# A change to a kernel

A Trainium2 kernel in raw Bass. Each change is traced through the code before it is run; then its result is given, and at the end why.

## The inputs

From the reference program:

~~~python
kernel_name = 'mk_cond_seq_d4_seqx_r4_8a67de'
~~~

The reference program's inputs, by name, type and shape:

~~~text
x: float32 [128, 64, 256]
itok_B_0_15: int32 [128]
itok_B_34_63: int32 [128]
fside_Bx16xSxS_0: float32 [128, 16, 64, 64]
condB_theta: float32 [128]
condB_phi: float32 [128]
condB_safetyscore: float32 [128]
mask_Bx1xSxS_bk0: bool [128, 1, 64, 64]
L0_cond_down_W: float32 [64, 256]
L0_cond_down_b: float32 [64]
L0_cond_up_W: float32 [256, 64]
L0_cond_up_b: float32 [256]
L0_cond_expert_W: float32 [16, 64, 64]
L0_cond_expert_b: float32 [16, 64]
L0_cond_domain_emb: float32 [16, 64]
L0_cond_ln_gamma: float32 [256]
L0_cond_ln_beta: float32 [256]
L1_cond_W_ada: float32 [256, 512]
L1_cond_b_ada: float32 [512]
L1_cond_Wq: float32 [256, 256]
L1_cond_bq: float32 [256]
L1_cond_Wk: float32 [256, 256]
L1_cond_bk: float32 [256]
L1_cond_Wv: float32 [256, 256]
L1_cond_bv: float32 [256]
L1_cond_Wo: float32 [256, 256]
L1_cond_bo: float32 [256]
L1_cond_W1: float32 [256, 1024]
L1_cond_b1: float32 [1024]
L1_cond_W2: float32 [1024, 256]
L1_cond_b2: float32 [256]
L1_cond_g2: float32 [256]
L1_cond_beta2: float32 [256]
L3_cond_U: float32 [256, 32]
L3_cond_V: float32 [256, 32]
L3_cond_safety_bias: float32 [256]
L3_cond_gate_w1: float32 [64, 256]
L3_cond_gate_b1: float32 [64]
L3_cond_gate_w2: float32 [1, 64]
L3_cond_gate_b2: float32 [1]
L3_cond_resp_w: float32 [256, 32]
L3_cond_resp_b: float32 [256]
~~~

## The kernel

This version passes the check below. Parts that the changes do not touch are left out, as marked.

~~~python
from contextlib import ExitStack
import numpy as np
import concourse.bass as bass
from concourse import mybir
ALU = mybir.AluOpType
ACT = mybir.ActivationFunctionType
AX = mybir.AxisListType.X
F32 = mybir.dt.float32
BF16 = mybir.dt.bfloat16
I32 = mybir.dt.int32
U8 = mybir.dt.uint8
P = 128
B, S, D = 128, 64, 256
H, DH = 16, 16
# ... lines 15 to 17 left out
R = 32
KC = D // P
FC = F // P
TILE_B = P // S
NT = B // TILE_B
ST = 4
NST = NT // ST
STB = ST * TILE_B
N = ST * P
SLOTS = 4
GRP = 4
VW = DH + 1
# ... lines 30 to 34 left out
COLS = {}
# ... lines 36 to 39 left out
    COLS[_name] = slice(_at, _at + _n)
    _at += _n
NCOL = _at
class Done:
    def __init__(self, sem, steps):
        self.sem, self.steps, self.per, self.next = sem, steps, len(steps), 0
    def at(self, step, rnd):
        return rnd * self.per + (self.steps.index(step) + 1)
    def step(self, step):
        assert self.steps[self.next % self.per] == step, (step, self.steps[self.next % self.per])
        self.next += 1
        return self.sem, 1
def tiles(*names, n=ST):
    return [f"{name}{i}" for i in range(n) for name in names]
def build(nc, a, out):
    ctx = ExitStack()
    with ctx:
        def sb(name, shape, dt=F32):
            return ctx.enter_context(nc.sbuf_tensor(name, shape, dt))
        def sem(name):
            return ctx.enter_context(nc.semaphore(name))
        ps_s = ctx.enter_context(nc.psum_tensor("ps_s", [P, 2, 512], F32))
        ps_o = ctx.enter_context(nc.psum_tensor("ps_o", [P, 2, 512], F32))
        ps_l = ctx.enter_context(nc.psum_tensor("ps_l", [P, 4, 512], F32))
        wq, wk, wv, wo = (sb(n, [P, KC, D]) for n in ("wq", "wk", "wv", "wo"))
        w1 = sb("w1", [P, KC, F])
        w2 = sb("w2", [P, FC, D])
        wdown = sb("wdown", [P, KC, A])
        wup = sb("wup", [P, D])
        gate_w1 = sb("gate_w1", [P, KC, A])
        resp = sb("resp", [R + 2, D])
        basis_p = sb("basis_p", [P, KC, R])
        cols = sb("cols", [P, NCOL])
        rows = sb("rows", [P, 3, D])
# ... lines 74 to 84 left out
        rot_c = sb("rot_c", [P, NT, 4])
        rot_s = sb("rot_s", [P, NT, 4])
        modh = sb("modh", [P, NT])
# ... lines 88 to 96 stand in the diff
        basis_t = gs.enter_context(nc.sbuf_tensor("basis_t", [P, KC, D], F32))
        basis_r = gs.enter_context(nc.sbuf_tensor("basis_r", [P, KC, R], F32))
        gmask = gs.enter_context(nc.sbuf_tensor("gmask", [2 * R, P], F32))
        rmod = gs.enter_context(nc.sbuf_tensor("rmod", [2 * R, 1], F32))
        cnt = gs.enter_context(nc.sbuf_tensor("cnt", [2 * R, 1], F32))
        halfs = gs.enter_context(nc.sbuf_tensor("halfs", [2 * R, 1], F32))
        gseps = gs.enter_context(nc.sbuf_tensor("gseps", [2 * R, 1], F32))
        scr = ExitStack()
        with scr, nc.Block() as block:
            def tmp(name, shape, dt=F32):
                return scr.enter_context(nc.sbuf_tensor(name, shape, dt))
            loaded = scr.enter_context(nc.semaphore("loaded"))
            made = scr.enter_context(nc.semaphore("made"))
            dchain = scr.enter_context(nc.semaphore("dchain"))
            pchain = scr.enter_context(nc.semaphore("pchain"))
            achain = scr.enter_context(nc.semaphore("achain"))
            tchain = scr.enter_context(nc.semaphore("tchain"))
            wada = tmp("wada", [P, KC, 2 * D])
# ... lines 115 to 145 left out
            def _(sp):
                for dst, src in loads:
                    sp.dma_start(dst, src).then_inc(loaded, 16)
            @block.gpsimd
            def _(pool):
                n = [0]
                def link(ins):
                    n[0] += 1
                    ins.then_inc(pchain, 1)
                    pool.wait_ge(pchain, n[0])
# ... lines 156 to 162 left out
                link(nc.gpsimd.memset(gmask[0:R, 0:R], 1.0))
                link(nc.gpsimd.memset(gmask[R:2 * R, R:2 * R], 1.0))
                link(nc.gpsimd.iota(rmod[0:R, :], pattern=[[0, 1]], base=0, channel_multiplier=1,
                                    allow_small_or_imprecise_dtypes=True))
                link(nc.gpsimd.iota(rmod[R:2 * R, :], pattern=[[0, 1]], base=0, channel_multiplier=1,
# ... lines 168 to 173 left out
                                    allow_small_or_imprecise_dtypes=True))
                link(nc.gpsimd.memset(cnt[:], 0.0))
                link(nc.gpsimd.memset(neghalf[:], -0.5))
# ... lines 177 to 182 stand in the diff
                pe.wait_ge(made, 1)
                pe.wait_ge(dchain, D_EMB)
                for m in range(2 * KC):
                    for k in range(KC):
                        last = nc.tensor.matmul(ps_l[:, 0, m * B:(m + 1) * B], wada[:, k, m * P:(m + 1) * P], emb[:, k, :],
                                                start=(k == 0), stop=(k == KC - 1))
                last.then_inc(tchain, 1)
                hot = erf_[:].rearrange("e t (j h) -> e t j h", h=TILE_B)
                for h in range(TILE_B):
                    for t in range(2):
                        last = nc.tensor.matmul(ps_l[h * A:(h + 1) * A, 1, 0:NT], etab[:, t, :], hot[:, t, :, h],
# ... lines 194 to 204 left out
            def _(dve):
                n = [0]
                def link(ins):
                    n[0] += 1
                    ins.then_inc(dchain, 1)
                    dve.wait_ge(dchain, n[0])
# ... lines 211 to 252 left out
                link(v.tensor_scalar(half_b1[:], cols[:, COLS["b1"]], 0.5, None, ALU.mult))
                link(v.tensor_scalar(half_gb2[:], cols[:, COLS["gate_b2"]], 0.5, None, ALU.mult))
                link(v.tensor_scalar(cols[:, COLS["bq"]], cols[:, COLS["bq"]], 0.25, None, ALU.mult))
                dve.wait_ge(tchain, 2)
                for k in range(KC):
                    link(v.tensor_scalar(scale1[:, k, :], ps_l[:, 0, k * B:(k + 1) * B],
                                         cols[:, COLS["b_scale"].start + k:COLS["b_scale"].start + k + 1], 1.0, ALU.add, ALU.add))
                    link(v.tensor_scalar(shift[:, k, :], ps_l[:, 0, (KC + k) * B:(KC + k + 1) * B],
                                         cols[:, COLS["b_shift"].start + k:COLS["b_shift"].start + k + 1], None, ALU.add))
                link(v.tensor_copy(bias_e[:], ps_l[:, 1, 0:NT]))
        with gs, ExitStack() as scr, nc.Block() as block:
            sel_e = scr.enter_context(nc.sbuf_tensor("sel_e", [2 * R, 1], F32))
            later = scr.enter_context(nc.sbuf_tensor("later", [2 * R, 1], F32))
            sel = scr.enter_context(nc.sbuf_tensor("sel", [2 * R, 2, P], F32))
            sq = scr.enter_context(nc.sbuf_tensor("sq", [2 * R, D], F32))
            pr = scr.enter_context(nc.sbuf_tensor("pr", [2 * R, D], F32))
            g = scr.enter_context(nc.sbuf_tensor("g", [2 * R, 12], F32))
            gs_row = scr.enter_context(nc.semaphore("gs_row"))
            gs_go = scr.enter_context(nc.semaphore("gs_go"))
            gs_sq = scr.enter_context(nc.semaphore("gs_sq"))
            gs_norm = scr.enter_context(nc.semaphore("gs_norm"))
            gs_dve = scr.enter_context(nc.semaphore("gs_dve"))
            gs_mm = scr.enter_context(nc.semaphore("gs_mm"))
            gs_end = scr.enter_context(nc.semaphore("gs_end"))
# ... lines 277 to 282 stand in the diff
            dn_mm = scr.enter_context(nc.semaphore("dn_mm"))
# ... lines 284 to 295 stand in the diff
                    pe.wait_ge(gs_go, i + 1)
                    nc.tensor.matmul(ps_o[:, 1, 0:D], sel[:, q, :], uv[:], start=True, stop=True).then_inc(gs_row, 1)
                    nc.tensor.matmul(ps_o[:, 0, 0:D], sel[:, q, :], uv[:], start=True, stop=True).then_inc(gs_row, 1)
                with pe.Fori(0, NST // 2) as t:
                    for b in range(2):
                        s = t * 2 + b
                        rows_out(s * GSS, 0)
                        pe.wait_ge(x_in[b], (t + 1) * 16)
                        for k in range(KC):
                            for i in range(ST):
                                last = nc.tensor.transpose(ps_s[:, k, i * P:(i + 1) * P] if b == 0 else ps_l[:, 2 + k, i * P:(i + 1) * P],
# ... lines 307 to 310 left out
                        pe.wait_ge(dn_act, t * 2 + 1)
                        ps = ps_l[:, b]
                        for h in range(TILE_B):
                            for k in range(KC):
                                xv = xta[:, b, k].rearrange("p (i h q) -> p i h q", i=ST, h=TILE_B)
# ... lines 316 to 333 left out
            def _(dve):
                v = nc.vector
                def pick(q, base):
                    v.tensor_scalar(sel_e[:], rmod[:], cnt[:], None, ALU.is_equal).then_inc(gs_dve, 1)
                    dve.wait_ge(gs_dve, base + 1)
                    v.tensor_scalar(sel[:, q, :], gmask[:], sel_e[:], None, ALU.mult).then_inc(gs_dve, 1)
                pick(0, 0)
                dve.wait_ge(gs_dve, 2)
                v.tensor_scalar(sel_e[:], sel_e[:], 1.0, None, ALU.mult).then_inc(gs_go, 1)
                with dve.Fori(0, NST // 2) as t:
                    for b in range(2):
                        s = t * 2 + b
                        for q in range(GSS):
# ... lines 347 to 349 left out
                            v.tensor_scalar(cnt[:], cnt[:], 1.0, None, ALU.add).then_inc(gs_dve, 1)
                            dve.wait_ge(gs_dve, base + 2)
                            pick(1 - q, base + 2)
                            if q == 1:
                                for k in range(KC):
                                    dve.wait_ge(dn_tr, s * KC + (k + 1))
                                    v.tensor_copy(xta[:, b, k, :], ps_s[:, k, :] if b == 0 else ps_l[:, 2 + k, :]).then_inc(dn_xt, 1)
                            dve.wait_ge(gs_row, i * 2 + 2)
                            v.tensor_tensor(pr[:], ps_o[0:2 * R, 0, 0:D], uv[:], ALU.mult).then_inc(gs_dve, 1)
# ... lines 359 to 361 left out
                            v.tensor_scalar(g[:, 5:6], g[:, 3:4], later[:], -1.0, ALU.mult, ALU.mult).then_inc(gs_dve, 1)
# ... lines 363 to 365 left out
                            v.tensor_scalar(g[:, 6:7], g[:, 5:6], g[:, 4:5], g[:, 4:5], ALU.mult, ALU.mult).then_inc(gs_dve, 1)
                            dve.wait_ge(gs_dve, base + 9)
                            v.scalar_tensor_tensor(uv[:], ps_o[0:2 * R, 0, 0:D], g[:, 6:7], uv[:], ALU.mult, ALU.add).then_inc(gs_go, 1)
                            dve.wait_ge(gs_go, i + 2)
                dve.wait_ge(gs_norm, 2 * R + 2)
                v.reciprocal(g[:, 11:12], g[:, 10:11]).then_inc(gs_end, 1)
                dve.wait_ge(gs_end, 1)
                v.tensor_scalar(uv[:], uv[:], g[:, 11:12], None, ALU.mult).then_inc(gs_end, 1)
                dve.wait_ge(gs_end, 2)
                v.tensor_copy(vcopy[:], uv[R:2 * R, :]).then_inc(gs_end, 1)
                dve.wait_ge(gs_mm, 1)
                v.tensor_copy(basis_r[:], ps_s[:, 0, 0:KC * R].rearrange("p (k r) -> p k r", k=KC)).then_inc(gs_end, 1)
                v.tensor_copy(basis_t[:], ps_s[:, 1, :].rearrange("p (k d) -> p k d", k=KC)).then_inc(gs_end, 1)
                dve.wait_ge(gs_mm, 2)
                v.tensor_copy(basis_p[:], ps_o[:, 0, 0:KC * R].rearrange("p (k r) -> p k r", k=KC)).then_inc(gs_end, 1)
# ... lines 381 to 386 stand in the diff
                        s = t * 2 + b
                        for q in range(GSS):
                            act.wait_ge(gs_row, (s * GSS + q) * 2 + 1)
# ... lines 390 to 396 stand in the diff
            @block.gpsimd
            def _(pool):
                with pool.Fori(0, R) as i:
# ... lines 400 to 402 left out
                    nc.gpsimd.tensor_tensor(g[:, 2:3], g[:, 1:2], gseps[:], ALU.add).then_inc(gs_norm, 1)
                pool.wait_ge(gs_sq, R + 1)
                nc.gpsimd.tensor_tensor(g[:, 9:10], g[:, 8:9], halfs[:], ALU.pow).then_inc(gs_norm, 1)
                pool.wait_ge(gs_norm, 2 * R + 1)
                nc.gpsimd.tensor_tensor(g[:, 10:11], g[:, 9:10], gseps[:], ALU.add).then_inc(gs_norm, 1)
        fs = [sb(f"fs{i}", [P, H, S]) for i in range(ST)]
# ... lines 409 to 423 stand in the diff
        yt = sb("yt", [P, KC, N])
        ptok = sb("ptok", [P, ST, D])
        ht = sb("ht", [P, KC, N])
        tz = sb("tz", [P, 2, 2, N])
# ... lines 428 to 434 stand in the diff
        fst, pst = sb("fst", [P, 2, ST, 6]), sb("pst", [P, ST, 6])
        fmv, pmv = sb("fmv", [P, 2, ST, 2]), sb("pmv", [P, ST, 2])
        frs, prs = sb("frs", [P, 2, 2, ST]), sb("prs", [P, 2, ST])
        pooled = sb("pooled", [P, KC, STB])
        h1 = sb("h1", [A, STB])
# ... lines 440 to 456 stand in the diff
        att_dve = Done(sem("att_dve"), ["add0", "max0", "add1", "max1", "add2", "max2", "ra0", "ca0", "rb0", "cb0",
                                        "add3", "max3", "ra1", "ca1", "rb1", "cb1", "ra2", "ca2", "rb2", "cb2",
                                        "ra3", "ca3", "rb3", "cb3"])
        att_pool = Done(sem("att_pool"), ["sub0", "sub1", "xres", "sub2", "sub3"])
        att_act = Done(sem("att_act"), ["exp0", "ta0", "tb0", "exp1", "ta1", "tb1", "exp2", "ta2", "tb2", "exp3",
                                        "ta3", "tb3", "ct0", "ct1"])
        post_pe = Done(sem("post_pe"), ["wo0", "wo1", "yr0", "yr1", "hr0", "hr1"] + [f"w1_{f}" for f in range(FC)]
                       + ["w2_0", "w2_1"])
        post_dve = Done(sem("post_dve"), ["wo0", "wo1", "stat", "aggr", "norm", "h0", "h1"]
                        + [f"ff{f}" for f in range(FC)] + ["w2_0", "w2_1"])
        post_pool = Done(sem("post_pool"), ["eps", "rstd"])
        post_act = Done(sem("post_act"), ["y0", "y1"] + [f"w1_{f}" for f in range(FC)])
        rear_pe = Done(sem("rear_pe"), ["y2r0", "y2r1", "x2r0", "x2r1", "proj", "g1", "g2", "resp0", "resp1"])
        rear_dve = Done(sem("rear_dve"), ["rot0", "rot1", "pool", "h1x", "str", "resp0", "resp1"])
        rear_pool = Done(sem("rear_pool"), ["x2"])
        rear_act = Done(sem("rear_act"), ["x2t0", "x2t1", "pj", "h1", "g2"])
        ring = ["y2r0", "y2r1", "wo0", "wo1", "ex", "yr0", "yr1", "x2r0", "x2r1", "up0", "up1", "ta0", "tb0",
# ... lines 474 to 478 left out
        def rb(use):
            return ps_l[:, bank_of[use], :]
        block = ctx.enter_context(nc.Block())
        def col(name, k=0):
# ... lines 483 to 494 stand in the diff
                    sp.wait_ge(front_dve.sem, front_dve.at("up1", j))
                    x_load(j + 1)
                for i in T:
                    if att_next:
                        sp.wait_ge(att_pe.sem, att_pe.at(f"tb{i}", j))
# ... lines 500 to 502 left out
            def store(s):
                sp.wait_ge(rear_dve.sem, rear_dve.at("resp1", s))
                sp.dma_start(out[bass.ds(s, 1)].rearrange("o p i d -> (o p) i d"), ob).then_inc(o_out, 16)
            x_load(0)
            for i in T:
# ... lines 508 to 510 left out
            with sp.Fori(2, NST - 1) as j:
                rnd(j, True, True, True)
            rnd(NST - 1, False, False, True)
            rnd(NST, False, False, True)
            store(NST - 1)
            sp.wait_ge(o_out, 16 * (NST + 1))
        @block.tensor
        def _(pe):
            mm, tr = nc.tensor.matmul, nc.tensor.transpose
            user = {}
            def bank(use, done, step, s, j):
# ... lines 522 to 526 left out
                return ps_l[:, b]
            BACK = {id(front_dve): 1, id(front_act): 1, id(att_act): 0, id(post_dve): -1, id(post_act): -1,
                    id(rear_dve): -2, id(rear_act): -2}
            def scores(i, s, j):
                if i == 0:
                    pe.wait_ge(front_dve.sem, front_dve.at("kt1", s))
                    prev = ("add3", s - 1)
                else:
                    prev = (f"add{i - 1}", s)
                if not (isinstance(s, int) and s == 0 and i == 0):
                    pe.wait_ge(att_dve.sem, att_dve.at(*prev))
                mv = maskneg[:, bass.ds(s * ST + i, 1), :].to_broadcast([P, H // 2, S])
                for b in range(2):
# ... lines 540 to 548 stand in the diff
                p2 = fs[i][:].rearrange("p (m t) k -> p m (t k)", t=2)
                for b, n in ((0, "ta"), (1, "tb")):
                    ps = bank(f"{n}{i}", att_act, f"{n}{i}", s, j)
                    for m in range(4):
                        last = tr(ps[:, m * P:(m + 1) * P], p2[:, b * 4 + m, :], ident[:])
                    last.then_inc(*att_pe.step(f"{n}{i}"))
            def context(i, s, j):
                if i == 0:
                    pe.wait_ge(front_dve.sem, front_dve.at("v1", s))
                for b, n, r in ((0, "oa", "a"), (1, "ob", "b")):
# ... lines 559 to 563 left out
                    for m in range(4):
                        w = TILE_B * 2 * VW
                        last = mm(ps_o[:, b, m * w:(m + 1) * w], ptr[:, i % 2, b * 4 + m, :],
                                  vbd[:, i, b * 4 + m], start=True, stop=True)
                    last.then_inc(*att_pe.step(f"{n}{i}"))
            def context_t(s, j):
                for c in range(KC):
                    ps = bank(f"ct{c}", att_act, f"ct{c}", s, j)
                    pe.wait_ge(att_dve.sem, att_dve.at("cb3", s))
                    for i in T:
                        last = tr(ps[:, i * P:(i + 1) * P], ctok[:, i, c * P:(c + 1) * P], ident[:])
                    last.then_inc(*att_pe.step(f"ct{c}"))
# ... lines 576 to 582 stand in the diff
                        r = slice(h * A, (h + 1) * A)
                        last = mm(ps[r, i * S:(i + 1) * S], wsel[r, i, :], gcur[r, i * S:(i + 1) * S], start=True, stop=True)
                last.then_inc(*front_pe.step("ex"))
            def up(s, j):
                pe.wait_ge(front_dve.sem, front_dve.at("ex", s))
                for b in range(2):
                    ps = bank(f"up{b}", front_dve, f"up{b}", s, j)
                    for i in range(2):
                        last = mm(ps[:, i * D:(i + 1) * D], eh[:, 2 * b + i, :], wup[:], start=True, stop=True)
                    last.then_inc(*front_pe.step(f"up{b}"))
            def x_by_feature(s, j):
                pe.wait_ge(front_dve.sem, front_dve.at("norm1", s))
                for c in range(KC):
                    ps = bank(f"xr{c}", front_dve, f"xs{c}", s, j)
                    for i in T:
                        last = tr(ps[:, i * P:(i + 1) * P], tok[:, i, c * P:(c + 1) * P], ident[:])
                    last.then_inc(*front_pe.step(f"xr{c}"))
            def project(name, w, done, s, j):
                pe.wait_ge(front_pool.sem, front_pool.at("sh1", s))
                for b in range(2):
                    ps = bank(f"{name}{b}", done, f"{name}{b}", s, j)
                    for i in range(2):
                        for k in range(KC):
                            last = mm(ps[:, i * D:(i + 1) * D], xt[:, k, (2 * b + i) * P:(2 * b + i + 1) * P], w[:, k, :],
# ... lines 607 to 616 left out
            def keys_t(b, s, j):
                if True:
# ... lines 619 to 625 left out
                    last.then_inc(*front_pe.step(f"kt{b}"))
# ... lines 627 to 678 left out
            def response(s, j):
                for b in range(2):
                    ps = bank(f"resp{b}", rear_dve, f"resp{b}", s, j)
                    pe.wait_ge(rear_act.sem, rear_act.at("pj", s))
# ... lines 683 to 686 left out
            def rnd(j, front, att, post, rear):
# ... lines 688 to 708 left out
                if post:
                    pe.wait_ge(post_dve.sem, post_dve.at("norm", p))
# ... lines 711 to 717 left out
                if front: x_by_feature(f, j)
                if post: ff1(range(6, FC), p, j)
                if att: probs_t(3, j, j)
                if front: project("q", wq, front_act, f, j); project("k", wk, front_act, f, j)
                if att: context(3, j, j)
                if post: ff2(0, p, j)
                if front:
                    project("v", wv, front_dve, f, j)
                    queries_t(f, j)
                if att: context_t(j, j)
# ... lines 728 to 734 stand in the diff
            with pe.Fori(2, NST - 1) as j:
                rnd(j, True, True, True, True)
            rnd(NST - 1, False, True, True, True)
            rnd(NST, False, False, True, True)
            rnd(NST + 1, False, False, False, True)
        @block.vector
        def _(dve):
            v = nc.vector
            def softmax(i, s):
# ... lines 744 to 746 left out
                v.tensor_tensor(flat, ps_s[:].rearrange("p b n -> p (b n)"), flat, ALU.add).then_inc(*att_dve.step(f"add{i}"))
                dve.wait_ge(att_dve.sem, att_dve.at(f"add{i}", s))
                v.reduce_max(mx[:, i, :], fs[i][:], axis=AX).then_inc(*att_dve.step(f"max{i}"))
            def context(i, s):
                for b, r in ((0, "a"), (1, "b")):
                    dve.wait_ge(att_pe.sem, att_pe.at(f"o{r}{i}", s))
                    o = ps_o[:, b, 0:4 * TILE_B * 2 * VW].rearrange("p (m h t w) -> p m h t w", m=4, h=TILE_B, t=2)
                    for h in range(TILE_B):
                        rows_h = slice(h * S, (h + 1) * S)
                        last = v.reciprocal(rc[rows_h, b, :].rearrange("p (m t) -> p m t", t=2), o[rows_h, :, h, :, DH])
# ... lines 757 to 765 left out
            def expert(s):
                dve.wait_ge(front_pe.sem, front_pe.at("ex", s))
                for h in range(TILE_B):
                    r = slice(h * A, (h + 1) * A)
                    last = v.tensor_tensor(eh[r, :, h * S:(h + 1) * S], rb("ex")[r, 0:ST * S].rearrange("p (i q) -> p i q", i=ST),
                                           bias_e[r, bass.ds(s * ST, ST)].unsqueeze(2).to_broadcast([A, ST, S]), ALU.add)
                last.then_inc(*front_dve.step("ex"))
            def up(s):
                dve.wait_ge(fetch_pool.sem, fetch_pool.at("upb", s))
                for b in range(2):
                    dve.wait_ge(front_pe.sem, front_pe.at(f"up{b}", s))
                    v.tensor_tensor(tok[:, 2 * b:2 * b + 2, :], rb(f"up{b}").rearrange("p (i d) -> p i d", i=2),
                                    xin[:, 0, 2 * b:2 * b + 2, :], ALU.add).then_inc(*front_dve.step(f"up{b}"))
            def stats(src, st, mv, done, n, s, need):
                dve.wait_ge(*need)
                for i in T:
                    last = v.bn_stats(st[:, i, :], src[:, i, :])
                last.then_inc(*done.step(f"stat{n}"))
                dve.wait_ge(done.sem, done.at(f"stat{n}", s))
                v.memset(spare[:, 3 + (0 if n == "" else 1 + n):4 + (0 if n == "" else 1 + n)], 0.0)
                for i in T:
                    last = v.bn_aggr(mv[:, i, :], st[:, i, :])
                last.then_inc(*done.step(f"aggr{n}"))
            def norm(src, mv, rs, done, n, pool, s):
                dve.wait_ge(pool.sem, pool.at(f"rstd{n}", s))
# ... lines 791 to 796 stand in the diff
                    v.tensor_tensor(xt[:, c, :].rearrange("p (b q) -> p b q", b=STB), rb(f"xr{c}").rearrange("p (b q) -> p b q", b=STB),
                                    scale1[:, c, bass.ds(s * STB, STB)].unsqueeze(2).to_broadcast([P, STB, S]),
                                    ALU.mult).then_inc(*front_dve.step(f"xs{c}"))
            def values(s):
                for b in range(2):
                    dve.wait_ge(front_pe.sem, front_pe.at(f"v{b}", s))
                    ps = rb(f"v{b}").rearrange("p (i m t w) -> p i m t w", i=2, t=2, w=DH)
                    for h in range(TILE_B):
                        for t in range(2):
                            last = v.tensor_copy(vbd[t * S:(t + 1) * S, 2 * b:2 * b + 2, :, h, t, 0:DH], ps[h * S:(h + 1) * S, :, :, t, :])
                    last.then_inc(*front_dve.step(f"v{b}"))
            def queries(s):
                for i in T:
                    dve.wait_ge(front_pe.sem, front_pe.at(f"qt{i}", s))
                    v.scalar_tensor_tensor(qbd[:, i].rearrange("p s (h q) -> p (s h) q", h=TILE_B),
                                           rb(f"qt{i}").rearrange("p (s q) -> p s q", q=S), 0.25,
                                           cols[:, COLS["bq"]].unsqueeze(2).to_broadcast([P, 2 * SLOTS, S]),
                                           ALU.mult, ALU.add).then_inc(*front_dve.step(f"qt{i}"))
            def keys(b, s):
# ... lines 816 to 822 stand in the diff
                dve.wait_ge(att_pool.sem, att_pool.at("xres", s))
                for m in range(KC):
                    dve.wait_ge(post_pe.sem, post_pe.at(f"wo{m}", s))
                    v.scalar_tensor_tensor(yt[:, m, :], rb(f"wo{m}"), col("bo", m), xres[:, m, :], ALU.add,
                                           ALU.add).then_inc(*post_dve.step(f"wo{m}"))
            def h_t(s):
                for c in range(KC):
                    dve.wait_ge(post_pe.sem, post_pe.at(f"hr{c}", s))
                    v.tensor_scalar(ht[:, c, :], rb(f"hr{c}"), col("g2", c), col("beta2", c), ALU.mult,
                                    ALU.add).then_inc(*post_dve.step(f"h{c}"))
            def ff(fr, s):
                for f in fr:
                    dve.wait_ge(post_act.sem, post_act.at(f"w1_{f}", s))
                    v.scalar_tensor_tensor(big[:, f, :], tz[:, f % 2, 0, :], 1.0, tz[:, f % 2, 1, :], ALU.add,
                                           ALU.mult).then_inc(*post_dve.step(f"ff{f}"))
            def ff2(m, s):
                dve.wait_ge(post_pe.sem, post_pe.at(f"w2_{m}", s))
                v.scalar_tensor_tensor(yt[:, m, :], rb(f"w2_{m}"), col("b2", m), yt[:, m, :], ALU.add,
                                       ALU.add).then_inc(*post_dve.step(f"w2_{m}"))
            def rotate(s):
                for b in range(2):
                    dve.wait_ge(rear_pe.sem, rear_pe.at(f"y2r{b}", s))
                    v.tensor_tensor(x2[:, 2 * b:2 * b + 2, :].rearrange("p i (n w) -> p i n w", w=4),
                                    rb(f"y2r{b}").rearrange("p (i n w) -> p i n w", i=2, w=4),
# ... lines 847 to 856 left out
            def hidden(s):
                dve.wait_ge(rear_act.sem, rear_act.at("h1", s))
                v.tensor_copy(h1x, h1[:].unsqueeze(2).to_broadcast([A, STB, S])).then_inc(*rear_dve.step("h1x"))
            def strength(s):
                dve.wait_ge(rear_act.sem, rear_act.at("g2", s))
                v.scalar_tensor_tensor(stren[:], gt[:], 1.0, modh[:, bass.ds(s * ST, ST)], ALU.add,
                                       ALU.mult).then_inc(*rear_dve.step("str"))
            def response(s):
                dve.wait_ge(rear_dve.sem, rear_dve.at("str", s))
                dve.wait_ge(o_out, (s + 1) * 16)
                for b in range(2):
                    dve.wait_ge(rear_pe.sem, rear_pe.at(f"resp{b}", s))
                    for i in range(2):
                        t = 2 * b + i
                        last = v.scalar_tensor_tensor(ob[:, t, :], rb(f"resp{b}")[:, i * D:(i + 1) * D], stren[:, t:t + 1], x2[:, t, :],
                                                      ALU.mult, ALU.add)
                    last.then_inc(*rear_dve.step(f"resp{b}"))
            def rnd(j, front, att, post, rear):
# ... lines 875 to 878 left out
                if front: expert(f)
                if att: softmax(1, j)
                if front: up(f)
                if rear: pool(r)
                if post:
                    stats(ptok, pst, pmv, post_dve, "", p, (post_act.sem, post_act.at("y1", p)))
                if post: norm(ptok, pmv, prs[:, 1], post_dve, "", post_pool, p)
# ... lines 886 to 888 left out
                if front: stats(tok, fst[:, 0], fmv[:, 0], front_dve, 0, f, (front_dve.sem, front_dve.at("up1", f)))
                if att: context(0, j)
                if rear:
# ... lines 892 to 902 stand in the diff
                if front: modulate(f)
                if post: ff(range(6, FC), p)
                if att: context(3, j)
                if post: ff2(0, p)
                if front:
                    values(f)
                    queries(f)
# ... lines 910 to 928 stand in the diff
            with dve.Fori(2, NST - 1) as j:
                rnd(j, True, True, True, True)
            rnd(NST - 1, False, True, True, True)
            rnd(NST, False, False, True, True)
            rnd(NST + 1, False, False, False, True)
        @block.scalar
        def _(act):
# ... lines 936 to 939 left out
            def probs(i, s):
                for b, n in ((0, "ta"), (1, "tb")):
                    act.wait_ge(att_pe.sem, att_pe.at(f"{n}{i}", s))
                    fn(ptr[:, i % 2, b * 4:(b + 1) * 4, :].rearrange("p m q -> p (m q)"), rb(f"{n}{i}"), ACT.Copy).then_inc(*att_act.step(f"{n}{i}"))
            def context_t(s):
                for c in range(KC):
                    act.wait_ge(att_pe.sem, att_pe.at(f"ct{c}", s))
                    fn(ctx_t[:, c, :], rb(f"ct{c}"), ACT.Identity, bias=col("bv", c)).then_inc(*att_act.step(f"ct{c}"))
            def tokens(name, dst, s):
                for b in range(2):
                    act.wait_ge(front_pe.sem, front_pe.at(f"{name}{b}", s))
                    for h in range(TILE_B):
# ... lines 952 to 954 left out
            def y(s):
                for b in range(2):
                    act.wait_ge(post_pe.sem, post_pe.at(f"yr{b}", s))
                    fn(ptok[:, 2 * b:2 * b + 2, :], rb(f"yr{b}").rearrange("p (i d) -> p i d", i=2), ACT.Copy).then_inc(*post_act.step(f"y{b}"))
            def ff(fr, s):
                for f in fr:
# ... lines 961 to 964 left out
                    fn(tz[:, f % 2, 1, :], rb(f"w1_{f}"), ACT.Identity, bias=half_b1[:, f:f + 1], scale=0.5).then_inc(*post_act.step(f"w1_{f}"))
            def x2_t(s):
                for c in range(KC):
                    act.wait_ge(rear_pe.sem, rear_pe.at(f"x2r{c}", s))
                    fn(x2t[:, c, :], rb(f"x2r{c}"), ACT.Copy).then_inc(*rear_act.step(f"x2t{c}"))
            def gate1(s):
                act.wait_ge(rear_pe.sem, rear_pe.at("proj", s))
                fn(pj[0:R, :], rb("proj")[0:R, :], ACT.Copy).then_inc(*rear_act.step("pj"))
                act.wait_ge(rear_pe.sem, rear_pe.at("g1", s))
                fn(h1[:], rb("g1")[0:A, 0:STB], ACT.Relu, bias=cols[0:A, COLS["gate_b1"]], scale=1.0 / S).then_inc(*rear_act.step("h1"))
            def gate2(s):
                act.wait_ge(rear_pe.sem, rear_pe.at("g2", s))
                fn(gt[:], rb("g2")[:, 0:ST], ACT.Tanh, bias=half_gb2[:], scale=0.5).then_inc(*rear_act.step("g2"))
            def rnd(j, front, att, post, rear):
# ... lines 979 to 985 left out
                if post: ff(range(0, 4), p)
                if att: probs(2, j); exp(3, j)
                if post: ff(range(4, FC), p)
# ... lines 989 to 995 stand in the diff
            with act.Fori(2, NST - 1) as j:
                rnd(j, True, True, True, True)
            rnd(NST - 1, False, True, True, True)
            rnd(NST, False, False, True, True)
            rnd(NST + 1, False, False, False, True)
        @block.gpsimd
        def _(pool):
            gp = nc.gpsimd
            def carry_pool(k):
                gp.tensor_tensor(spare[:, k:k + 1], neghalf[:, 0:1], neghalf[:, 0:1], ALU.mult)
            def gather(s):
                if not (isinstance(s, int) and s == 0):
                    pool.wait_ge(front_pe.sem, front_pe.at("ex", s - 1))
                    carry_pool(0)
                gp.tensor_copy(gnow[:], gidx[:, bass.ds(s * ST, ST)]).then_inc(*fetch_pool.step("gnow"))
                pool.wait_ge(fetch_pool.sem, fetch_pool.at("gnow", s))
                carry_pool(1)
                for i in T:
# ... lines 1014 to 1020 stand in the diff
            def rstd(mv, rs, dve_done, pool_done, n, s):
                pool.wait_ge(dve_done.sem, dve_done.at(f"aggr{n}", s))
# ... lines 1023 to 1033 stand in the diff
                    xv = xt[:, c, :].rearrange("p (b q) -> p b q", b=STB)
                    gp.tensor_tensor(xv, xv, shift[:, c, bass.ds(s * STB, STB)].unsqueeze(2).to_broadcast([P, STB, S]),
                                     ALU.add).then_inc(*front_pool.step(f"sh{c}"))
            def sub(i, s):
                pool.wait_ge(att_dve.sem, att_dve.at(f"max{i}", s))
                gp.tensor_tensor(fs[i][:], fs[i][:], mx[:, i, :].unsqueeze(2).to_broadcast([P, H, S]),
                                 ALU.subtract).then_inc(*att_pool.step(f"sub{i}"))
            def residual(s):
# ... lines 1042 to 1044 left out
                gp.tensor_copy(xres[:], xt[:]).then_inc(*att_pool.step("xres"))
            def x2_sum(s):
                pool.wait_ge(rear_dve.sem, rear_dve.at("rot1", s))
                gp.tensor_tensor(x2[:], x2[:], swp, ALU.add).then_inc(*rear_pool.step("x2"))
            def rnd(j, front, att, post, rear, fetch=True):
# ... lines 1050 to 1052 left out
                if att: sub(1, j)
                if post: rstd(pmv, prs, post_dve, post_pool, "", p)
                if att: residual(j); sub(2, j)
                if fetch: gather(f + 1)
# ... lines 1057 to 1063 stand in the diff
            gather(0)
            up_bias(0)
            rnd(-1, True, False, False, False)
            rnd(0, True, True, False, False)
            rnd(1, True, True, True, False)
            with pool.Fori(2, NST - 2) as j:
                rnd(j, True, True, True, True)
            rnd(NST - 2, True, True, True, True, fetch=False)
            rnd(NST - 1, False, True, True, True, fetch=False)
            rnd(NST, False, False, True, True, fetch=False)
            rnd(NST + 1, False, False, False, True, fetch=False)
# ... lines 1075 to 1077 left out
def kernel(x, itok_B_0_15, itok_B_34_63, fside_Bx16xSxS_0, condB_theta, condB_phi, condB_safetyscore, mask_Bx1xSxS_bk0,
# ... lines 1079 to 1085 left out
    f32 = np.float32
    arr = lambda t: np.asarray(t)
    slots = np.arange(H).reshape(SLOTS, GRP)
# ... lines 1089 to 1095 stand in the diff
    def by_slot(vec):
        v = arr(vec).astype(f32)[qk_cols].reshape(SLOTS, GRP, 1, DH)
        return np.broadcast_to(v, (SLOTS, GRP, TILE_B, DH)).transpose(1, 2, 3, 0).reshape(P, SLOTS)
    def chunks(vec):
        return arr(vec).reshape(-1, P).T
# ... lines 1101 to 1104 left out
    bq = np.zeros((GRP, TILE_B, DH, SLOTS, TILE_B), f32)
    bq_rows = by_slot(L1_cond_bq).reshape(GRP, TILE_B, DH, SLOTS)
    for h in range(TILE_B):
        bq[:, h, :, :, h] = bq_rows[:, h]
    half = D // 2
    freq = np.exp(np.arange(half, dtype=f32) * f32(-np.log(10000.0) / (half - 1))).astype(f32)
    parts = {
        "bk": by_slot(L1_cond_bk), "bq": bq.reshape(P, 2 * SLOTS), "bv": chunks(L1_cond_bv), "bo": chunks(L1_cond_bo),
        "b1": chunks(L1_cond_b1), "b2": chunks(L1_cond_b2), "g2": chunks(L1_cond_g2), "beta2": chunks(L1_cond_beta2),
        "b_scale": chunks(arr(L1_cond_b_ada)[:D]), "b_shift": chunks(arr(L1_cond_b_ada)[D:]),
        "gate_b1": padded(arr(L3_cond_gate_b1)), "down_b": np.tile(arr(L0_cond_down_b), TILE_B)[:, None],
# ... lines 1116 to 1150 left out
~~~

## The check

Each version is built for the chip and then run in the instruction-level simulator with its race detector on. The run must end, and the outputs must be finite and agree with the reference within bounds. A version can fail by a data race, a semaphore race, a deadlock, NaN or inf, wrong values, a read of memory that it has not written, or a refusal by the build. The simulator fills memory that was never written with NaN and refuses most reads of bytes that still belong to an earlier tile.

## Change 1, to the kernel above

~~~diff
--- before.py
+++ after.py
@@ -88,9 +88,15 @@
         neghalf = sb("neghalf", [P, ST])
         eps = sb("eps", [P, ST])
         spare = sb("spare", [P, 6])
-        gel = sb("gel", [P, NST, ST * S])
+        gel = nc.dram_tensor("gel", (NST, P, ST * S), F32, kind="Internal").ap()
         xin = sb("xin", [P, 2, ST, D])
         big = sb("big", [P, FC, N])
+        eh = sb("eh", [P, ST, P])
+        qtok = sb("qtok", [P, ST, H, TILE_B, DH])
+        ktok = sb("ktok", [P, ST, H, TILE_B, DH])
+        kbd = sb("kbd", [P, ST, SLOTS, 2, S])
+        vbd = sb("vbd", [P, ST, H // 2, TILE_B, 2, VW])
+        pj = sb("pj", [R + 2, N])
         gs = ExitStack()
         uv = gs.enter_context(nc.sbuf_tensor("uv", [2 * R, D], F32))
         vcopy = gs.enter_context(nc.sbuf_tensor("vcopy", [R, D], F32))
@@ -177,6 +183,12 @@
                 link(nc.gpsimd.memset(eps[:], LN_EPS))
                 link(nc.gpsimd.memset(gseps[:], GS_EPS))
                 nc.gpsimd.memset(halfs[:], 0.5).then_inc(made, 1)
+                for buf in (eh, qtok, ktok, kbd, vbd):
+                    nc.gpsimd.memset(buf[:], 0.0)
+                link(nc.gpsimd.memset(pj[:], 1.0))
+                for h in range(TILE_B):
+                    for t in range(2):
+                        link(nc.gpsimd.memset(vbd[t * S:(t + 1) * S, :, :, h, t, DH:VW], 1.0))
             @block.tensor
             def _(pe):
                 pe.wait_ge(loaded, LOADS)
@@ -277,6 +289,8 @@
             GSS = R // NST
             assert GSS == KC
             xta = scr.enter_context(nc.sbuf_tensor("xta", [P, 2, KC, N], F32))
+            gout = scr.enter_context(nc.sbuf_tensor("gout", [P, 2, ST * S], F32))
+            gel_out = [scr.enter_context(nc.semaphore(f"gel_out{b}")) for b in range(2)]
             x_in = [scr.enter_context(nc.semaphore(f"dn_x{b}")) for b in range(2)]
             dn_tr = scr.enter_context(nc.semaphore("dn_tr"))
             dn_xt = scr.enter_context(nc.semaphore("dn_xt"))
@@ -284,12 +298,20 @@
             dn_act = scr.enter_context(nc.semaphore("dn_act"))
             @block.sync
             def _(sp):
+                def gel_store(s, b):
+                    sp.wait_ge(dn_act, s + 2)
+                    sp.dma_start(gel[bass.ds(s, 1)].rearrange("o p n -> (o p) n"), gout[:, b, :]).then_inc(gel_out[b], 16)
                 for b in range(2):
                     sp.dma_start(xin[:, b], a["x"][b]).then_inc(x_in[b], 16)
                 with sp.Fori(1, NST // 2) as t:
                     for b in range(2):
                         sp.wait_ge(dn_tr, t * (2 * KC) + (b - 1) * KC)
                         sp.dma_start(xin[:, b], a["x"][bass.ds(t * 2 + b, 1)].rearrange("o p i d -> (o p) i d")).then_inc(x_in[b], 16)
+                        gel_store(t * 2 + (b - 2), b)
+                for b in range(2):
+                    gel_store(NST - 2 + b, b)
+                for b in range(2):
+                    sp.wait_ge(gel_out[b], 16 * (NST // 2 + 1))
             @block.tensor
             def _(pe):
                 def rows_out(i, q):
@@ -381,6 +403,8 @@
                 dve.wait_ge(gs_end, 6)
             @block.scalar
             def _(act):
+                for b in range(2):
+                    nc.scalar.activation(spare[:, 1 + b:2 + b], cols[:, COLS["down_b"]], ACT.Copy).then_inc(gel_out[b], 16)
                 nc.scalar.activation(spare[:, 0:1], cols[:, COLS["down_b"]], ACT.Gelu).then_inc(dn_act, 1)
                 with act.Fori(0, NST // 2) as t:
                     for b in range(2):
@@ -390,7 +414,8 @@
                             nc.scalar.activation(sq[:], ps_o[0:2 * R, 1, 0:D], ACT.Square, accum_out=g[:, 0:1]).then_inc(gs_sq, 1)
                             if q == GSS - 1:
                                 act.wait_ge(dn_mm, s + 1)
-                                nc.scalar.activation(gel[:, bass.ds(s, 1), :], ps_l[:, b:b + 1, 0:ST * S], ACT.Gelu,
+                                act.wait_ge(gel_out[b], (t + 1) * 16)
+                                nc.scalar.activation(gout[:, b, :], ps_l[:, b, 0:ST * S], ACT.Gelu,
                                                      bias=cols[:, COLS["down_b"]]).then_inc(dn_act, 1)
                 act.wait_ge(gs_go, R + 1)
                 nc.scalar.activation(sq[:], uv[:], ACT.Square, accum_out=g[:, 8:9]).then_inc(gs_sq, 1)
@@ -409,15 +434,10 @@
         wsel = sb("wsel", [P, ST, A])
         gnow = sb("gnow", [P, ST], I32)
         gcur = sb("gcur", [P, ST * S])
-        eh = sb("eh", [P, ST, P])
         tok = sb("tok", [P, ST, D])
         xt = sb("xt", [P, KC, N])
         xres = sb("xres", [P, KC, N])
-        qtok = sb("qtok", [P, ST, H, TILE_B, DH])
-        ktok = sb("ktok", [P, ST, H, TILE_B, DH])
         qbd = sb("qbd", [P, ST, SLOTS, P])
-        kbd = sb("kbd", [P, ST, SLOTS, GRP, S])
-        vbd = sb("vbd", [P, ST, H // 2, TILE_B, 2, VW])
         ptr = sb("ptr", [P, 2, H // 2, P])
         ctok = sb("ctok", [P, ST, D])
         ctx_t = sb("ctx_t", [P, KC, N])
@@ -428,7 +448,6 @@
         x2 = sb("x2", [P, ST, D])
         swp = big[:, 4:6, :].rearrange("p f (i d) -> p (f i) d", i=2)
         x2t = ht
-        pj = sb("pj", [R + 2, N])
         ob = xin[:, 1]
         mx = sb("mx", [P, ST, H])
         rc = sb("rc", [P, 2, H // 2])
@@ -440,17 +459,16 @@
         h1x = big[0:A, 6, :].rearrange("a (b q) -> a b q", b=STB)
         gt = sb("gt", [P, ST])
         stren = sb("stren", [P, ST])
-        zeroed = sem("zeroed")
-        x_in, g_in, o_out = sem("x_in"), sem("g_in"), sem("o_out")
+        x_in, gel_in, g_in, o_out = sem("x_in"), sem("gel_in"), sem("g_in"), sem("o_out")
         f_in = [sem(f"f_in{i}") for i in range(ST)]
         T = range(ST)
         front_pe = Done(sem("front_pe"), ["ex", "up0", "up1", "xr0", "xr1", "q0", "q1", "k0", "k1", "v0", "v1",
                                           "qt0", "qt1", "qt2", "qt3", "kt0", "kt1"])
-        front_dve = Done(sem("front_dve"), ["ex", "up0", "up1", "stat0", "aggr0", "norm0", "stat1", "aggr1", "norm1",
+        front_dve = Done(sem("front_dve"), ["ex", "up0", "up1", "stat0", "aggr0", "norm0", "beta", "stat1", "aggr1", "norm1",
                                             "xs0", "xs1", "v0", "v1", "qt0", "qt1", "qt2", "qt3", "kt0", "kt1"])
-        front_pool = Done(sem("front_pool"), ["eps0", "rstd0", "gamma", "beta", "eps1", "rstd1",
+        front_pool = Done(sem("front_pool"), ["eps0", "rstd0", "eps1", "rstd1",
                                               "sh0", "sh1"])
-        fetch_pool = Done(sem("fetch_pool"), ["gnow", "gcur", "upb"])
+        fetch_pool = Done(sem("fetch_pool"), ["gnow", "upb"])
         front_act = Done(sem("front_act"), ["q0", "q1", "k0", "k1"])
         att_pe = Done(sem("att_pe"), ["sc0", "sc1", "ta0", "tb0", "sc2", "oa0", "ob0", "ta1", "tb1", "sc3", "oa1", "ob1",
                                       "ta2", "tb2", "oa2", "ob2", "ta3", "tb3", "oa3", "ob3", "ct0", "ct1"])
@@ -483,12 +501,13 @@
             c = COLS[name].start + k
             return cols[:, c:c + 1]
         def pos(slot, g):
-            return g % 2, (g // 2) * SLOTS * S + slot * S
+            return g // 2, (g % 2) * SLOTS * S + slot * S
         @block.sync
         def _(sp):
             def bias_load(i, tile):
                 sp.dma_start(fs[i][:], a["fside"][bass.ds(tile, 1)].rearrange("o p h k -> (o p) h k")).then_inc(f_in[i], 16)
             def x_load(s):
+                sp.dma_start(gcur[:], gel[bass.ds(s, 1)].rearrange("o p n -> (o p) n")).then_inc(gel_in, 16)
                 sp.dma_start(xin[:, 0], a["x"][bass.ds(s, 1)].rearrange("o p i d -> (o p) i d")).then_inc(x_in, 16)
             def rnd(j, front, att_next, rear):
                 if front:
@@ -540,9 +559,9 @@
                     mm(ps_s[:, b, :], ident16[:], mv, start=True, stop=False)
                 for slot in range(SLOTS):
                     for b in range(2):
+                        hb = slice(64 * b, 64 * b + 64)
                         last = mm(ps_s[:, b, :].rearrange("p (g s k) -> p g s k", g=2, s=SLOTS)[:, :, slot, :],
-                                  qbd[:, i, slot, :], kbd[:, i, slot, b:GRP:2, :],
-                                  start=False, stop=(slot == SLOTS - 1))
+                                  qbd[hb, i, slot, :], kbd[hb, i, slot], start=False, stop=(slot == SLOTS - 1))
                 last.then_inc(*att_pe.step(f"sc{i}"))
             def probs_t(i, s, j):
                 pe.wait_ge(att_act.sem, att_act.at(f"exp{i}", s))
@@ -576,7 +595,7 @@
             def expert(s, j):
                 ps = bank("ex", front_dve, "ex", s, j)
                 pe.wait_ge(g_in, (s + 1) * (16 * ST))
-                pe.wait_ge(fetch_pool.sem, fetch_pool.at("gcur", s))
+                pe.wait_ge(gel_in, (s + 1) * 16)
                 tr(ps[:, ST * S:ST * S + P], ident[:], ident[:])
                 for i in T:
                     for h in range(TILE_B):
@@ -728,7 +747,6 @@
                 if front: keys_t(0, f, j)
                 if post: ff2(1, p, j)
                 if front: keys_t(1, f, j)
-            pe.wait_ge(zeroed, 6)
             rnd(-1, True, False, False, False)
             rnd(0, True, True, False, False)
             rnd(1, True, True, True, False)
@@ -791,6 +809,16 @@
                 for i in T:
                     last = v.tensor_scalar(src[:, i, :], src[:, i, :], mv[:, i, 0:1], rs[:, i:i + 1], ALU.subtract, ALU.mult)
                 last.then_inc(*done.step(f"norm{n}"))
+            def affine(s):
+                dve.wait_ge(front_dve.sem, front_dve.at("aggr0", s))
+                for i in T:
+                    last = v.scalar_tensor_tensor(tok[:, i, :], tok[:, i, :], fmv[:, 0, i, 0:1], rows[:, 0, :], ALU.subtract, ALU.mult)
+                last.then_inc(*front_dve.step("norm0"))
+                dve.wait_ge(front_dve.sem, front_dve.at("norm0", s))
+                dve.wait_ge(front_pool.sem, front_pool.at("rstd0", s))
+                for i in T:
+                    last = v.scalar_tensor_tensor(tok[:, i, :], tok[:, i, :], frs[:, 0, 1, i:i + 1], rows[:, 1, :], ALU.mult, ALU.add)
+                last.then_inc(*front_dve.step("beta"))
             def modulate(s):
                 for c in range(KC):
                     dve.wait_ge(front_pe.sem, front_pe.at(f"xr{c}", s))
@@ -816,7 +844,7 @@
                 dve.wait_ge(front_pe.sem, front_pe.at(f"kt{b}", s))
                 for g in range(GRP):
                     rg = slice(32 * g, 32 * g + 32)
-                    last = v.tensor_tensor(kbd[rg, 2 * b:2 * b + 2, :, g, :], rb(f"kt{b}")[rg].rearrange("p (i s q) -> p i s q", i=2, q=S),
+                    last = v.tensor_tensor(kbd[rg, 2 * b:2 * b + 2, :, g % 2, :], rb(f"kt{b}")[rg].rearrange("p (i s q) -> p i s q", i=2, q=S),
                                            cols[rg, COLS["bk"]].unsqueeze(1).unsqueeze(3).to_broadcast([32, 2, SLOTS, S]), ALU.add)
                 last.then_inc(*front_dve.step(f"kt{b}"))
             def out_proj(s):
@@ -892,11 +920,11 @@
                     strength(r)
                     response(r)
                 if att: softmax(3, j)
-                if front: norm(tok, fmv[:, 0], frs[:, 0, 1], front_dve, 0, front_pool, f)
+                if front: affine(f)
                 if att: context(1, j)
                 if post: ff(range(0, 4), p)
                 if front:
-                    stats(tok, fst[:, 1], fmv[:, 1], front_dve, 1, f, (front_pool.sem, front_pool.at("beta", f)))
+                    stats(tok, fst[:, 1], fmv[:, 1], front_dve, 1, f, (front_dve.sem, front_dve.at("beta", f)))
                     norm(tok, fmv[:, 1], frs[:, 1, 1], front_dve, 1, front_pool, f)
                 if post: ff(range(4, 6), p)
                 if att: context(2, j)
@@ -910,19 +938,7 @@
                     keys(0, f)
                 if post: ff2(1, p)
                 if front: keys(1, f)
-            v.memset(eh[:], 0.0).then_inc(zeroed, 1)
             v.memset(ob[:, 0, 0:1], 0.0).then_inc(o_out, 16)
-            v.memset(vbd[:], 0.0).then_inc(zeroed, 1)
-            v.memset(pj[:], 1.0)
-            v.memset(qtok[:], 0.0)
-            v.memset(kbd[:], 0.0).then_inc(zeroed, 1)
-            v.memset(ktok[:], 0.0).then_inc(zeroed, 1)
-            dve.wait_ge(zeroed, 4)
-            for h in range(TILE_B):
-                for t in range(2):
-                    last = v.memset(vbd[t * S:(t + 1) * S, :, :, h, t, DH:VW], 1.0)
-            last.then_inc(zeroed, 2)
-            dve.wait_ge(zeroed, 6)
             rnd(-1, True, False, False, False)
             rnd(0, True, True, False, False)
             rnd(1, True, True, True, False)
@@ -989,7 +1005,6 @@
                 if att: probs(3, j)
                 if front: tokens("q", qtok, f); tokens("k", ktok, f)
                 if att: context_t(j)
-            act.wait_ge(zeroed, 6)
             rnd(-1, True, False, False, False)
             rnd(0, True, True, False, False)
             rnd(1, True, True, True, False)
@@ -1014,7 +1029,6 @@
                     gp.indirect_dma_start(out=wsel[:, i, :], out_offset=None, in_=a["expert_w"],
                                           in_offset=bass.IndirectOffsetOnAxis(ap=gnow[:, i:i + 1], axis=0)
                                           ).then_inc(g_in, 16)
-                gp.tensor_copy(gcur[:], gel[:, bass.ds(s, 1), :].rearrange("p o n -> p (o n)")).then_inc(*fetch_pool.step("gcur"))
             def up_bias(s):
                 pool.wait_ge(x_in, (s + 1) * 16)
                 gp.tensor_tensor(xin[:, 0], xin[:, 0], rows[:, 2:3, :].to_broadcast([P, ST, D]), ALU.add).then_inc(*fetch_pool.step("upb"))
@@ -1023,11 +1037,6 @@
                 gp.tensor_tensor(rs[:, 0, :], mv[:, :, 1], eps[:], ALU.add).then_inc(*pool_done.step(f"eps{n}"))
                 pool.wait_ge(pool_done.sem, pool_done.at(f"eps{n}", s))
                 gp.tensor_tensor(rs[:, 1, :], rs[:, 0, :], neghalf[:], ALU.pow).then_inc(*pool_done.step(f"rstd{n}"))
-            def affine(s):
-                pool.wait_ge(front_dve.sem, front_dve.at("norm0", s))
-                gp.tensor_tensor(tok[:], tok[:], rows[:, 0:1, :].to_broadcast([P, ST, D]), ALU.mult).then_inc(*front_pool.step("gamma"))
-                pool.wait_ge(front_pool.sem, front_pool.at("gamma", s))
-                gp.tensor_tensor(tok[:], tok[:], rows[:, 1:2, :].to_broadcast([P, ST, D]), ALU.add).then_inc(*front_pool.step("beta"))
             def shifts(s):
                 for c in range(KC):
                     pool.wait_ge(front_dve.sem, front_dve.at(f"xs{c}", s))
@@ -1057,7 +1066,6 @@
                 if front: rstd(fmv[:, 0], frs[:, 0], front_dve, front_pool, 0, f)
                 if att: sub(3, j)
                 if front:
-                    affine(f)
                     rstd(fmv[:, 1], frs[:, 1], front_dve, front_pool, 1, f)
                     shifts(f)
                 if fetch: up_bias(f + 1)
@@ -1089,7 +1097,7 @@
     n_of = np.empty((SLOTS, GRP), int)
     for slot in range(SLOTS):
         for g in range(GRP):
-            n_of[slot, g] = (g % 2) * (H // 2) + (g // 2) * SLOTS + slot
+            n_of[slot, g] = (g // 2) * (H // 2) + (g % 2) * SLOTS + slot
     order = np.argsort(n_of.ravel())
     block_head = n_of.ravel()
     qk_cols = (block_head[:, None] * DH + np.arange(DH)).ravel()
~~~

### Trace

1. Hunks in order.
 - `gel` becomes DRAM (16, 128, 256); `eh, qtok, ktok, kbd, vbd, pj` are allocated before `gs`, and `kbd` shrinks from GRP to 2 blocks.
 - Setup Pool gains the memsets.
 - The second block gains `gout`, `gel_out[b]`, SP stores, ACT priming and an ACT wait.
 - Later allocations of the moved buffers go; `zeroed` goes, `gel_in` arrives; `Done` lists change.
 - `pos` and `n_of` swap g%2 with g//2; `x_load` also loads `gcur`.
 - Score matmuls use 64 partitions; `expert` waits on `gel_in`.
 - DVE gets `affine`, Pool loses it; `keys` uses g%2; the `zeroed` memsets and waits go.

2. Space. `gel` frees 16*256*4 = 16384 bytes per partition and `kbd` frees 8192, so the main phase shrinks. The early phases gain 2048 + 8192 + 8192 + 8192 + 8704 + 2048 = 37376, less 16384, and `gout` adds 2048. The main phase holds `fs` (16384), `qbd`, `ptr`, `tz` (8192 each), and seven or more 4096-byte buffers that the early phases do not. Some setup temporaries are not printed, so an exact early peak cannot be formed, but there is a wide margin against the main phase.

3. Setup memsets. Five memsets carry no increment; then `link(nc.gpsimd.memset(pj[:], 1.0))` waits. Could the ones in `vbd[t*S:(t+1)*S, ..., DH:VW]` be overtaken by the zeros? The Trainium skill's GPSIMD page says that consecutive Pool instructions do not synchronise different cores, but core k serves partitions 16k to 16k+15 of every instruction. Each byte of `vbd` is zeroed and set by the same core, in its own order, and the wait on pj stands between. The four ones-writes touch disjoint (h, t) pieces and are linked. `made` is signalled earlier, by `halfs`, and PE's wait `made >= 1` guards none of the new bytes.

4. Readers of those buffers. The removed waits were `zeroed >= 6` on PE, ACT and DVE. All users of eh, qtok, ktok, kbd, vbd and pj are in the third block. The Pool stream of the first block ends in linked instructions, and block ends already separate bytes such as `scale1`, `shift` and `bias_e`, which are produced there and read later. First reads therefore find written bytes. The DVE also used `zeroed` only for its own memsets; `v.memset(ob[:, 0, 0:1], 0.0).then_inc(o_out, 16)` stays, so `o_out` still begins at 16.

5. Gel stores, counts. ACT priming puts 16 on each `gel_out[b]`, and the first Gelu puts 1 on `dn_act`. Gelu of s leaves `dn_act` at s+2, matching `sp.wait_ge(dn_act, s + 2)`. At t=0, ACT waits for 16, which is the priming. At t=1, s=2 waits 32: priming plus store 0. At t=7 it waits 128: priming plus seven stores. SP issues stores 0,1 at t=1, up to 12,13 at t=7, then 14,15. Final value is 16 + 8*16 = 144, equal to `16 * (NST // 2 + 1)`. Can two stores share a semaphore in flight? Store s waits for Gelu s, which waits for the full increment of store s-2, so only one is outstanding.

6. Deadlock in that loop? SP at t=1, b=0 waits dn_tr 2 (tile 0 transposed), loads x for tile 2, then waits dn_act 2, the Gelu of tile 0. That Gelu needs `dn_mm` 1 and the priming. At b=1 SP needs dn_tr 4, then dn_act 3; x for tiles 1 and 2 is already issued. At t=7, b=1 it needs dn_tr 28 and dn_act 15, Gelu of tile 13, whose x was loaded in trip 6. Gelu 14 needs store 12, issued in trip 7 at b=0 after Gelu 12. Each edge runs backward in tile number. PE's part of lines 307-310 is left out; the printed `pe.wait_ge(dn_act, t * 2 + 1)` still gets its counts.

7. DRAM ordering. `gout[:, b]` is rewritten only after its store's full 16. SP waits for 144 on both semaphores before leaving, so `gel` has landed before `x_load(0)` reads it. The DMA page states that the full increment means that the data landed. The operands are [128,256] on both sides, a plain HWDGE copy.

8. `gcur`. Load j+1 follows `front_dve.at("up1", j)`. That DVE step waited for PE's `up1`, counted after `ex` on `front_pe`, and `ex` was incremented by the last matmul reading `gcur`. Thus the overwrite follows the read. PE waits `(s + 1) * 16` on `gel_in`; load s+1 is issued only after that wait was passed, so no early increments can satisfy it. The SP loop reaches load 15 at j=14.

9. Removed Pool copy. `fetch_pool` is now gnow, upb; `gather` then `up_bias` step in that order. Does removal expose `gnow` or `wsel`? `gather(s)` still waits `ex` of s-1, and `ex` waited for all four gathers through `g_in`. The gathers still follow the wait on gnow.

10. Affine. DVE steps norm0 then beta sit after aggr0, as the list says. The first pass waits aggr0 and forms (tok-mean)*gamma; the second waits norm0 and rstd0 and forms tok*rstd+beta. `stats` waits for beta. This equals the former sequence apart from rounding. Scalars are [P,1], and rows[:, 0, :] is [P,D], legal for the op. Pool's order is rstd0, sub3, rstd1: rstd0 needs aggr0 only, sub3 needs max3, which precedes affine on DVE. No cycle forms. `frs[:,0]` is rewritten at s+1 only after aggr0(s+1), which DVE reaches past its reads.

11. Scores. Row group g owns partitions 32g to 32g+31. Half b holds g=2b and 2b+1, and `kbd[rg, ..., g % 2, :]` places them block-diagonally; the other block stays zero. The product [64,128] by [64,2,64] fills columns (g%2)*256 + slot*64 of bank b. `pos` and `n_of = (g//2)*8 + (g%2)*4 + slot` agree. The dropped half formerly multiplied zeros.

12. PSUM hazard: the skill's PSUM page warns that different row tiles writing one bank collide. Partitions 0-63 write only `ps_s[:, 0]`, 64-127 only `ps_s[:, 1]`. The mask matmul opens each bank over the full array with `start=True`, and later ones have `start=False`, so the written-bits remain set. Start partitions 0 and 64 match on both operands and are legal row positions.

13. Weighing: no step leaves a fault open. The riskiest new access is the reuse of `gout` against its DMA, closed by `act.wait_ge(gel_out[b], (t + 1) * 16)`; next is the 64-row score matmul, closed by one bank per half. Residual doubt lies in the unprinted setup temporaries and early SBUF peak. The forecast is that the version passes.

Verdict before the run: it passes the check (chance of passing: 83 in 100).

### Result

The version passed the check.

## Why change 1 passed

A near version failed with a data race:

~~~text
RaceCondition: Single-core race (core 0)
READ(fmv) without proper synchronization with prior op WRITE(fmv) which is DVE instruction #419, but this READ is only synchronized with DVE instructions through #417.
Prior Instruction I-2564 : DVE BNStatsAggregate out=[dt.float32@fmv_set:[[16, 128], [1, 2]]] in=[dt.float32@fst_set:[[48, 128], [1, 6]]] 
[cut]
~~~

From that version to this one:

~~~diff
--- before.py
+++ after.py
@@ -811,4 +811,5 @@
                 last.then_inc(*done.step(f"norm{n}"))
             def affine(s):
+                dve.wait_ge(front_dve.sem, front_dve.at("aggr0", s))
                 for i in T:
                     last = v.scalar_tensor_tensor(tok[:, i, :], tok[:, i, :], fmv[:, 0, i, 0:1], rows[:, 0, :], ALU.subtract, ALU.mult)
~~~

The easiest place to break was the move of the affine stage from Pool to DVE. Outside it, `norm` still starts with `dve.wait_ge(pool.sem, pool.at(f"rstd{n}", s))`, and Pool reaches `rstd` only after `pool.wait_ge(dve_done.sem, dve_done.at(f"aggr{n}", s))`. So the old first pass over `tok` was ordered after `bn_aggr` by way of Pool.

The new `affine` multiplies by gamma first and needs only the mean. Its `rstd0` wait comes after the first loop, so that loop reads `fmv[:, 0, i, 0:1]` with no help from Pool. `dve.wait_ge(front_dve.sem, front_dve.at("aggr0", s))` supplies the order.

The near version differs by that one line. Its message names a READ of `fmv` against the WRITE by DVE #419, I-2564, a `BNStatsAggregate`; the READ was synchronised only through #417. The reader is likely this first `scalar_tensor_tensor`.

The deciding rule comes from the message and the Trainium skill's VectorE page: program order on one engine does not make a read after write safe. That page measured on trn2 a [P,1] statistic read stale as the next op's scalar operand. On a chip, neither version was run.

The trace in hindsight. The forecast was right. Step 10 decided it: "The first pass waits aggr0" is the order whose absence failed in the near version, though step 13 ranked `gout` and the 64-row matmuls as the riskiest accesses instead.

Step 3 is false in "Each byte of `vbd` is zeroed and set by the same core". Cores are counted from the operand's start partition, so partitions 64-79 are zeroed by core 4 and, in the t=1 memsets, set by core 0. The order rests on the linked `pj` memset and its `pchain` wait, not on core identity.

Step 2's "wide margin" rested on left-out setup temporaries, and step 4 assumed what a block's end orders. The pass settles the build's space check and the simulator's view of both, nothing on the chip.

To carry over. When a stage moves onto the engine that produced its statistics, list the cross-engine wait that used to order the read. If the new first read comes before that wait, check for an explicit wait on the producer's semaphore, even on the same engine.
